# A change to a kernel

A Trainium2 kernel in raw Bass. Each change is traced through the code before it is run; then its result is given, and at the end why.

## The inputs

From the reference program:

~~~python
kernel_name = 'mk_xattn_ffn_d2_seqx_r8_c3dc7c'
~~~

The reference program's inputs, by name, type and shape:

~~~text
x: float32 [8, 128, 512]
ctx_4096: float32 [8, 128, 512]
L0_xattn_Wq: float32 [1536, 512]
L0_xattn_Wk: float32 [384, 512]
L0_xattn_Wv: float32 [384, 512]
L0_xattn_Wo: float32 [512, 1536]
L0_ffn_gate_w: float32 [512, 8]
L0_ffn_up_w: float32 [512, 1024]
L0_ffn_down_w: float32 [1024, 512]
L0_ffn_fc1_w: float32 [512, 256]
L0_ffn_fc2_w: float32 [256, 512]
L0_ffn_expert_w: float32 [256, 256]
L0_ffn_ln_gamma: float32 [512]
L0_ffn_ln_beta: float32 [512]
L1_xattn_Wq: float32 [512, 4096]
L1_xattn_bq: float32 [4096]
L1_xattn_Wkv: float32 [512, 2048]
L1_xattn_bkv: float32 [2048]
L1_xattn_Wo: float32 [4096, 512]
L1_xattn_bo: float32 [512]
L1_ffn_W: float32 [512, 512]
L1_ffn_b: float32 [512]
L1_ffn_A: float32 [512, 32]
L1_ffn_Bmat: float32 [32, 512]
L1_ffn_LiMEs: float32 [8, 32]
~~~

## The kernel

This version passes the check below. Parts that the changes do not touch are left out, as marked.

~~~python
from contextlib import ExitStack
import numpy as np
import concourse.bass as bass
from concourse import mybir
F32 = mybir.dt.float32
F32R = mybir.dt.float32r
ALU = mybir.AluOpType
ACT = mybir.ActivationFunctionType
AX = mybir.AxisListType
RMAX = bass.bass_isa.ReduceOp.max
P = 128
NB = 8
HID = 512
KT = HID // P
TOK = NB * P
HALF = TOK // 2
G = 4
NE = 8
RANK = 32
LN_EPS = 1e-5
class Attention:
    def __init__(self, name, kv_heads, hd, sources, bias, kv0, q0, o0):
        self.name, self.kv_heads, self.hd, self.sources, self.bias = name, kv_heads, hd, sources, bias
        self.kv0, self.q0, self.o0 = kv0, q0, o0
        self.keys = sources * P
        self.scale = float(1.0 / np.sqrt(hd))
        self.score_banks = self.keys * G // 512
        self.q_uses = G * 2
        self.kv_uses = sources * 4
        self.proj = self.q_uses + self.kv_uses
        self.evacs = self.proj // 2
        self.v_groups = sources
        self.double = sources == 1
# ... lines 34 to 46 left out
        self.bank = {use: order.index(use) % 4 for use in order}
    def proj_q(self, it, u):
        return self.kv_uses + it * self.proj + u + 1
    def proj_kv(self, it, u):
        return it * self.proj + u + 1
    def evac_q(self, it, u):
        return self.kv_uses // 2 + it * self.evacs + u // 2 + 1
    def evac_kv(self, it, u):
        return it * self.evacs + u // 2 + 1
    def wait_bank(self, pe, S, it, kind, n, q_drained=-1):
        first = self.order.index((kind, n))
        for at in range(first, first + (self.score_banks if kind == "s" else 1)):
            before, m = self.order[at - 4]
            if before == "q" and m > q_drained:
                pe.wait_ge(S.act_evac if m % 2 == 0 else S.dve_evac, self.evac_q(it, m))
            if before == "kv":
                pe.wait_ge(S.act_evac if m % 2 == 0 else S.dve_evac, self.evac_kv(it, m))
        before, m = self.order[at - 4]
        if before == "s":
            nth = m * self.score_banks + (at - 4 - self.order.index((before, m))) + 1
            pe.wait_ge(S.exp_done, it * (NB * self.score_banks) + nth)
class AttentionSems:
    def __init__(self, sem, prefix):
        self.proj_done = sem(f"{prefix}_proj_done")
        self.act_evac = sem(f"{prefix}_act_evac")
        self.dve_evac = sem(f"{prefix}_dve_evac")
        self.scores_done = sem(f"{prefix}_scores_done")
        self.max_raw = sem(f"{prefix}_max_raw")
        self.max_done = sem(f"{prefix}_max_done")
# ... lines 76 to 81 left out
        self.pv_done = sem(f"{prefix}_pv_done")
        self.o_hi_done = sem(f"{prefix}_o_hi_done")
        self.o_lo_done = sem(f"{prefix}_o_lo_done")
        self.y_done = sem(f"{prefix}_y_done")
        self.y_added = sem(f"{prefix}_y_added")
        self.vt_done = sem(f"{prefix}_vt_done")
        self.v_hi_done = sem(f"{prefix}_v_hi_done")
        self.v_lo_done = sem(f"{prefix}_v_lo_done")
class NormSems:
    def __init__(self, sem, prefix, bufs):
        self.bufs = bufs
        self.stat = sem(f"{prefix}_stat")
        self.var = sem(f"{prefix}_var")
        self.pool = sem(f"{prefix}_pool")
        self.rstd = sem(f"{prefix}_rstd")
        self.xn = sem(f"{prefix}_xn")
        self.t = sem(f"{prefix}_t")
        self.hi = sem(f"{prefix}_hi")
        self.lo = sem(f"{prefix}_lo")
# ... lines 101 to 140 left out
def build_program(nc, A, out):
# ... lines 142 to 144 left out
    EXPERT = L0.kv_heads
    UP = EXPERT + 1
    FC2 = L0.kv_heads
    DOWN = FC2 + 1
    F1_A = L1.kv0 + L1.kv_heads
    F1_W = L1.q0 + L1.kv_heads
    with ExitStack() as ctx:
        def sb(name, shape, dt=F32, stack=ctx):
            return stack.enter_context(nc.sbuf_tensor(name, shape, dt))
        def sem(name):
            return ctx.enter_context(nc.semaphore(name))
# ... lines 156 to 166 left out
        ident = sb("ident", [P, P])
# ... lines 168 to 175 left out
        neg_max_raw = sb("neg_max_raw", [P, 2, G])
        neg_max = sb("neg_max", [P, 2, G])
# ... lines 178 to 186 left out
            vT = sb("vT", [P, 2 * TOK], stack=st)
            prob = sb("prob", [P, 2, G * 2 * P], stack=st)
            pT_hi, pT_lo = sb("pT_hi", [P, 2, 512], F32R, st), sb("pT_lo", [P, 2, 512], F32R, st)
            v_hi, v_lo = sb("v_hi", [P, 16 * 96], F32R, st), sb("v_lo", [P, 16 * 96], F32R, st)
# ... lines 191 to 209 left out
            hd = sb("hd", [P, 2, NB, NE], stack=st)
# ... lines 211 to 215 left out
        work = ctx.enter_context(nc.psum_tensor("work", [P, 4, 512], F32))
        pt = ctx.enter_context(nc.psum_tensor("pt", [P, 2, 512], F32))
        ov = ctx.enter_context(nc.psum_tensor("ov", [P, 512], F32))
        yb = ctx.enter_context(nc.psum_tensor("yb", [P, 512], F32))
        y2 = [yb, ov]
        def o_buf(L, part, b):
            if L.double and b % 2:
                return (pT_hi, pT_lo)[part][:, 1, :].rearrange("p (g q) -> p g q", g=G)
            return (oT_hi, oT_lo)[part][:, :, :]
        def y_buf(L, b):
            return pt[:, 1, :] if L.double and b % 2 else yb[:, :]
        def xn_buf(n, b):
            if n.bufs == 2:
                return prob[:, b % 2, 0:HID] if n is N[0] else relu[:, b % 2, :]
            return vT[:, b % 4 * HID:(b % 4 + 1) * HID]
# ... lines 231 to 238 left out
        o_loaded, o_hi_done, o_lo_done = sem("o_loaded"), sem("o_hi_done"), sem("o_lo_done")
# ... lines 240 to 244 left out
        N = [NormSems(sem, f"ln{i}", 2 if i in (0, 2) else 4) for i in range(4)]
        NA = NormSems(sem, "ln_acc", NB)
# ... lines 247 to 251 left out
        def _(sp):
            def load(raw, src, loaded, lo_done, n):
                sp.wait_ge(lo_done, n)
                sp.dma_start(raw, src).then_inc(loaded, 16)
# ... lines 256 to 258 left out
            sp.dma_start(x[:, 0:4, :], A["x"][0:4].rearrange("b t d -> t b d")).then_inc(x_loaded[0], 16)
            sp.dma_start(ident[:, :], A["ident"]).then_inc(const_loaded, 16)
            sp.dma_start(gate_raw[:, :, :], A["gate"]).then_inc(const_loaded, 16)
            sp.dma_start(q_raw[:, 0:1536], A["l0_q"][0]).then_inc(q_loaded, 16)
# ... lines 263 to 288 left out
            load(q_raw[:, :], A["W"], q_loaded, q_lo_done, F1_W)
            sp.wait_ge(S1.scores_done, L1.kv_heads * NB)
            for dst, src in ((b_mat, "Bmat"), (limes, "LiMEs"), (limesT, "LiMEsT"), (b_bc, "b"), (odd_rows, "odd_rows")):
                sp.dma_start(dst[:, :], A[src]).then_inc(ffn1_loaded, 16)
# ... lines 293 to 297 left out
        def _(pe):
            def product(dst, pairs, first=True, last=True):
                n = len(pairs)
                for k, ((l_hi, l_lo), (r_hi, r_lo)) in enumerate(pairs):
                    pe.matmul(dst, l_hi, r_hi, start=first and k == 0, stop=False)
                    pe.matmul(dst, l_hi, r_lo, start=False, stop=False)
                    mm = pe.matmul(dst, l_lo, r_hi, start=False, stop=last and k == n - 1)
                return mm
            def weights(hi, lo, width, at, n):
                return [(hi[:, k * width + at:k * width + at + n], lo[:, k * width + at:k * width + at + n])
                        for k in range(KT)]
            def columns(hi, lo, at, n):
                return [(hi[:, k, at:at + n], lo[:, k, at:at + n]) for k in range(KT)]
            def project_kv(L, S, it, uses, bank_free=None):
                if uses[0] == 0:
                    pe.wait_ge(kv_lo_done, it + (L.kv0 + 1))
                for u in uses:
                    src, half, is_v = u // 4, u // 2 % 2, u % 2
                    hi, lo = (cT_hi, cT_lo) if src == 0 else (xT_hi, xT_lo)
                    if bank_free:
                        bank_free(u)
                    else:
                        L.wait_bank(pe, S, it - 1, "kv", u)
                    w = weights(kv_hi, kv_lo, 2 * L.hd, is_v * L.hd, L.hd)
                    product(work[0:L.hd, L.bank["kv", u], :], list(zip(w, columns(hi, lo, half * HALF, HALF))))\
                        .then_inc(S.proj_done, 1)
            def transpose_v(L, S, it):
                pe.wait_ge(S.dve_evac, L.evac_q(it, 1))
                for g in range(L.v_groups):
                    if g:
                        pe.wait_ge(S.v_lo_done, it * L.v_groups + g)
                    for j in range(8):
                        mm = pe.transpose(pt[:, j // 4, j % 4 * P:j % 4 * P + L.hd],
                                          vT[0:L.hd, (8 * g + j) * P:(8 * g + j + 1) * P], ident[0:L.hd, 0:L.hd])
                    mm.then_inc(S.vt_done, 1)
            def project_q(L, S, it, uses):
                for u in uses:
                    if u == 0:
                        pe.wait_ge(q_lo_done, it + (L.q0 + 1))
                    half, g = u // G, u % G
                    L.wait_bank(pe, S, it, "q", u)
                    w = weights(q_hi, q_lo, G * L.hd, g * L.hd, L.hd)
                    product(work[0:L.hd, L.bank["q", u], :], list(zip(w, columns(xT_hi, xT_lo, half * HALF, HALF))))\
                        .then_inc(S.proj_done, 1)
            def scores(L, S, it, b):
                if b % 4 == 0:
                    pe.wait_ge(S.act_evac, L.evac_q(it, 4 * (b // 4) + 2))
                    pe.wait_ge(S.dve_evac, L.evac_q(it, 4 * (b // 4) + 3))
                L.wait_bank(pe, S, it, "s", b, 4 * (b // 4) + 3)
                bank = L.bank["s", b]
                dst = work[:, bank:bank + L.score_banks, :].rearrange("p a (g k) -> p (a g) k", k=L.keys)
                for g in range(G):
                    mm = pe.matmul(dst[:, g, :], qT[0:L.hd, g, b * P:(b + 1) * P],
                                   kT[0:L.hd, b * L.keys:(b + 1) * L.keys], start=True, stop=True)
                mm.then_inc(S.scores_done, 1)
            def transpose_p(L, S, it, b):
                pe.wait_ge(S.norm_done, it * NB + (b + 1))
                if b == 0:
                    pe.wait_ge(S.v_lo_done, (it + 1) * L.v_groups)
                for c in range(L.sources):
                    for g in range(G):
                        mm = pe.transpose(pt[:, c, g * P:(g + 1) * P],
                                          prob[:, b % 2, g * L.keys + c * P:g * L.keys + (c + 1) * P],
                                          ident[:, :])
                mm.then_inc(S.pt_done, 1)
            def values(L, S, it, b):
                pe.wait_ge(S.pt_lo_done, it * NB + (b + 1))
                if b:
                    pe.wait_ge(S.o_lo_done, it * NB + b)
                pairs = []
                for c in range(L.sources):
                    at = (c * NB + b) * L.hd
                    pairs.append(((v_hi[:, at:at + L.hd], v_lo[:, at:at + L.hd]),
                                  (pT_hi[:, c, :], pT_lo[:, c, :])))
                product(ov[0:L.hd, :], pairs).then_inc(S.pv_done, 1)
            def output(L, S, it, b, heads=range(G)):
                if heads[0] == 0:
                    if b == 0:
                        pe.wait_ge(o_lo_done, it + (L.o0 + 1))
                    before = 2 if L.double else 1
                    if b >= before:
                        pe.wait_ge(S.y_added, it * NB + (b + 1 - before))
                    pe.wait_ge(S.o_lo_done, it * NB + (b + 1))
                mm = product(y_buf(L, b), [((o_buf(L, 0, b)[0:L.hd, g, :], o_buf(L, 1, b)[0:L.hd, g, :]),
                                            (o_hi[0:L.hd, g * HID:(g + 1) * HID], o_lo[0:L.hd, g * HID:(g + 1) * HID]))
                                           for g in heads], heads[0] == 0, heads[-1] == G - 1)
                if heads[-1] == G - 1:
                    mm.then_inc(S.y_done, 1)
            def attention_head(L, S, it, norm=None):
                project_q(L, S, it, range(4))
                transpose_v(L, S, it)
                for i in range(NB + 3):
                    if i < 2:
                        scores(L, S, it, i)
                        project_q(L, S, it, L.q_steps[i])
                    elif i == 2:
                        transpose_p(L, S, it, 0)
                        project_q(L, S, it, L.q_steps[2])
                        scores(L, S, it, 2)
                        values(L, S, it, 0)
                    elif i < NB:
                        if L.double:
                            transpose_p(L, S, it, i - 2)
                            output(L, S, it, i - 3, (0, 1))
                            scores(L, S, it, i)
                            values(L, S, it, i - 2)
                            output(L, S, it, i - 3, (2, 3))
                        else:
                            scores(L, S, it, i)
                            transpose_p(L, S, it, i - 2)
                            output(L, S, it, i - 3)
                            values(L, S, it, i - 2)
                    else:
                        if norm is None:
                            project_kv(L, S, it + 1, L.kv_steps[i - NB])
                        if i < NB + 2:
                            transpose_p(L, S, it, i - 2)
                        if norm is not None:
                            if i == NB:
                                pe.wait_ge(S.exp_done, (it + 1) * (NB * L.score_banks))
                            transpose_x(norm, 2 * (i - NB))
                            transpose_x(norm, 2 * (i - NB) + 1)
                        output(L, S, it, i - 3)
                        if i < NB + 2:
                            values(L, S, it, i - 2)
            def attention(L, S, norm):
                with pe.Fori(0, L.kv_heads - 1) as it:
                    attention_head(L, S, it)
                attention_head(L, S, L.kv_heads - 1, norm)
            def transpose_x(n, b, bank_free=None):
                pe.wait_ge(n.xn, b + 1)
                if bank_free:
                    bank_free()
                elif b >= 4:
                    pe.wait_ge(n.lo, b - 3)
                for k in range(KT):
                    mm = pe.transpose(work[:, b % 4, k * P:(k + 1) * P], xn_buf(n, b)[:, k * P:(k + 1) * P],
                                      ident[:, :])
                mm.then_inc(n.t, 1)
            def drained(n):
                pe.wait_ge(n.lo, NB)
# ... lines 439 to 442 left out
            for b in range(4):
                transpose_x(N[0], b, lambda: pe.wait_ge(S0.act_evac if b % 2 == 0 else S0.dve_evac,
                                                           L0.evac_kv(0, b)))
            pe.wait_ge(N[0].lo, 4)
            project_kv(L0, S0, 0, range(4, 6), lambda u: None)
            for b in range(4, 6):
                transpose_x(N[0], b, lambda: pe.wait_ge(S0.act_evac if b % 2 == 0 else S0.dve_evac,
                                                           L0.evac_kv(0, b)))
            for b in range(6, 8):
# ... lines 452 to 455 left out
            def fc1(half):
                pe.wait_ge(kv_lo_done, FC1 + 1)
                for m in range(2):
                    bank = 2 * half + m
                    pe.wait_ge(N[1].lo, 5 + bank)
                    product(work[:, bank, :], list(zip(weights(kv_hi, kv_lo, 256, m * P, P),
                                                       columns(xT_hi, xT_lo, half * HALF, HALF)))).then_inc(f0.lin, 1)
            def expert(half):
                pe.wait_ge(q_lo_done, EXPERT + 1)
                pe.wait_ge(f0.lin_lo, 4 * half + 2)
                for m in range(2):
                    product(work[:, 2 * half + m, :],
                            [((q_hi[:, k * 256 + m * P:k * 256 + (m + 1) * P],
                               q_lo[:, k * 256 + m * P:k * 256 + (m + 1) * P]),
                              (h_hi[:, k, half * HALF:(half + 1) * HALF], h_lo[:, k, half * HALF:(half + 1) * HALF]))
                             for k in range(2)]).then_inc(f0.lin, 1)
# ... lines 472 to 478 left out
            for b in range(NB):
                mm = product(pt[:, 0, b * NE:(b + 1) * NE],
                             [((xT_hi[:, k, b * P:(b + 1) * P], xT_lo[:, k, b * P:(b + 1) * P]),
                               (gate_hi[:, k, :], gate_lo[:, k, :])) for k in range(KT)])
            mm.then_inc(f0.gate, 1)
            expert(1)
            pe.wait_ge(o_lo_done, FC2 + 1)
            for b in range(NB):
                pe.wait_ge(f0.lin_lo, 4 if b < 4 else 8)
                if b >= 2:
                    pe.wait_ge(f0.added, b - 1)
# ... lines 490 to 493 left out
            def mlp_half(hf):
# ... lines 495 to 502 left out
                for b in range(NB):
                    pe.wait_ge(f0.h_lo, hf * 8 + (4 if b < 4 else 8))
                    pe.wait_ge(f0.added, hf * 8 + (NB + b - 1))
                    product(y2[b % 2][:, :],
# ... lines 507 to 518 left out
            for b in range(4, NB):
                transpose_x(N[2], b, lambda: pe.wait_ge(S1.act_evac if b % 2 == 0 else S1.dve_evac,
                                                           L1.evac_kv(0, b - 4)))
            drained(N[2])
            attention(L1, S1, N[3])
            def z_half(half):
                pe.wait_ge(kv_lo_done, F1_A + 1)
                pe.wait_ge(N[3].lo, 5 if half == 0 else NB)
                product(work[0:RANK, half, :], list(zip(weights(kv_hi, kv_lo, RANK, 0, RANK),
                                                        columns(xT_hi, xT_lo, half * HALF, HALF)))).then_inc(f1.z, 1)
            def big_h(b):
                if b >= 2:
                    pe.wait_ge(f1.H_added, b - 1)
                product(y2[b % 2][:, :],
                        [((xT_hi[:, k, b * P:(b + 1) * P], xT_lo[:, k, b * P:(b + 1) * P]),
                          (q_hi[:, k * HID:(k + 1) * HID], q_lo[:, k * HID:(k + 1) * HID]))
                         for k in range(KT)]).then_inc(f1.H, 1)
            z_half(0)
            pe.wait_ge(q_lo_done, F1_W + 1)
            pe.wait_ge(S1.y_added, L1.kv_heads * NB)
            big_h(0)
            transpose_x(N[3], 6)
# ... lines 541 to 549 left out
            for b in range(NB):
                mm = pe.matmul(work[:, 3, b * NE:(b + 1) * NE], zT[:, b * P:(b + 1) * P], limesT[:, :],
                               start=True, stop=True)
            mm.then_inc(f1.small, 1)
            big_h(2)
            pe.wait_ge(f1.small_evac, 2)
            pe.matmul(pt[:, 0, 0:2 * NB * NE], odd_rows[:, :], hd_raw[:, :, :, :].rearrange("p a b e -> p (a b e)"),
                      start=True, stop=True).then_inc(f1.picked, 1)
            for b in range(3, NB):
                big_h(b)
            pe.wait_ge(f1.w, 1)
            for b in range(NB):
                mm = pe.transpose(work[0:NE, b // 4, b % 4 * P:(b % 4 + 1) * P], lg[5][:, b, :], ident[:, :])
            mm.then_inc(f1.wT, 1)
            pe.wait_ge(f1.wT_evac, 1)
            for half in range(2):
                mm = pe.matmul(work[0:RANK, 2 + half, :], limes[:, :], wT[:, half * HALF:(half + 1) * HALF],
                               start=True, stop=True)
            mm.then_inc(f1.pmix, 1)
            pe.wait_ge(f1.zp, 2)
            for b in range(NB):
# ... lines 571 to 577 left out
        def _(act):
            def split_hi(hi, raw, n, rows, loaded, done, in_use, at, value):
                act.wait_ge(loaded, at * 16 + 16)
                if in_use is not None:
                    act.wait_ge(in_use, value)
                act.activation(hi[0:rows, 0:n], raw[0:rows, 0:n], ACT.Copy).then_inc(done, 1)
            def copy_bias(at):
                act.wait_ge(kv_loaded, at * 16 + 16)
                act.activation(bias_now[:, 0:6], kv_raw[:, 1024:1030], ACT.Copy).then_inc(bias_copied, 1)
            def evac_projection(L, S, dst, bank, done, col):
                act.wait_ge(S.proj_done, done)
                if L.bias:
                    act.activation(dst, work[0:L.hd, bank, :], ACT.Identity, bias=bias_now[:, col:col + 1])\
                        .then_inc(S.act_evac, 1)
                else:
                    act.activation(dst, work[0:L.hd, bank, :], ACT.Copy).then_inc(S.act_evac, 1)
            def evac_kv(L, S, it, uses):
                for u in uses:
                    if u % 2 == 0:
                        src, half = u // 4, u // 2 % 2
                        dst = kT[0:L.hd, 0:NB * L.keys].rearrange("p (b s k) -> p b s k", b=NB, k=P)
                        evac_projection(L, S, dst[:, 4 * half:4 * half + 4, src, :], L.bank["kv", u],
                                        L.proj_kv(it, u), G)
            def evac_q(L, S, it, uses):
                for u in uses:
                    if u % 2 == 0:
                        half, g = u // G, u % G
                        evac_projection(L, S, qT[0:L.hd, g, half * HALF:(half + 1) * HALF], L.bank["q", u],
                                        L.proj_q(it, u), g)
            def evac_v(L, S, it):
                for g in range(L.v_groups):
                    act.wait_ge(S.vt_done, it * L.v_groups + (g + 1))
                    act.activation(v_hi[:, 8 * g * L.hd:8 * (g + 1) * L.hd].rearrange("p (j d) -> p j d", d=L.hd),
                                   pt[:, :, :].rearrange("p a (j d) -> p (a j) d", d=P)[:, :, 0:L.hd], ACT.Copy)\
                        .then_inc(S.v_hi_done, 1)
            def head(L, S, it, norm, next_kv, next_q):
                split_hi(o_hi, o_raw, 2048, L.hd, o_loaded, o_hi_done, S.proj_done, it + L.o0, L.proj_q(it, 0))
                evac_q(L, S, it, range(4))
                evac_v(L, S, it)
                for i in range(NB + 3):
                    if i >= NB and norm is None:
                        evac_kv(L, S, it + 1, L.kv_steps[i - NB])
                    b = i - 2
                    if 2 <= i < NB + 2:
                        act.wait_ge(S.pt_done, it * NB + (b + 1))
                        act.activation(pT_hi[:, 0:L.sources, :], pt[:, 0:L.sources, :], ACT.Copy)\
                            .then_inc(S.pt_hi_done, 1)
                    if i == 2:
                        evac_q(L, S, it, L.q_steps[2])
                    if i < NB:
                        act.wait_ge(S.max_done, it * NB + (i + 1))
                        bank = L.bank["s", i]
                        s = work[:, bank:bank + L.score_banks, :].rearrange("p a (g k) -> p (a g) k", k=L.keys)
                        for g in range(G):
                            e = act.activation(prob[:, i % 2, g * L.keys:(g + 1) * L.keys], s[:, g, :], ACT.Exp,
                                               bias=neg_max[:, i % 2, g:g + 1], scale=L.scale,
                                               accum_out=exp_sum[:, i % 2, g:g + 1])
                            if (g + 1) % (G // L.score_banks) == 0:
                                e.then_inc(S.exp_done, 1)
                    if i < 2:
                        evac_q(L, S, it, L.q_steps[i])
                    if norm is not None and 4 <= i < NB:
                        normalise_x(norm, i - 4, x[:, i - 4, :])
                    if norm is not None and i >= NB:
                        norm_hi(norm, 2 * (i - NB))
                        normalise_x(norm, i - 4, x[:, i - 4, :])
                        norm_hi(norm, 2 * (i - NB) + 1)
                    if 2 <= i < NB + 2:
                        act.wait_ge(S.pv_done, it * NB + (b + 1))
                        act.activation(o_buf(L, 0, b)[0:L.hd], ov[0:L.hd, :].rearrange("p (g q) -> p g q", g=G),
                                       ACT.Copy).then_inc(S.o_hi_done, 1)
                    if i == 3:
                        if L.bias and norm is None:
                            act.wait_ge(S.dve_evac, L.evac_q(it, L.q_uses - 1))
                            copy_bias(it + (L.kv0 + 1))
                        split_hi(kv_hi, kv_raw, next_kv, P, kv_loaded, kv_hi_done, S.proj_done,
                                 it + (L.kv0 + 1), L.proj_kv(it, L.kv_uses - 1))
                    if i == 5:
                        split_hi(q_hi, q_raw, next_q, P, q_loaded, q_hi_done, S.proj_done,
                                 it + (L.q0 + 1), L.proj_q(it, L.q_uses - 1))
            def attention(L, S, norm, next_kv, next_q, own_kv, own_q):
                with act.Fori(0, L.kv_heads - 1) as it:
                    head(L, S, it, None, own_kv, own_q)
                head(L, S, L.kv_heads - 1, norm, next_kv, next_q)
            def normalise_x(n, b, src, dst=None):
                act.wait_ge(n.rstd, b + 1)
                if dst is None:
                    if b >= n.bufs:
                        act.wait_ge(n.t, b - n.bufs + 1)
                    dst = xn_buf(n, b)
                act.activation(dst, src, ACT.Identity, bias=minus_mean[:, b:b + 1], scale=rstd[:, b:b + 1])\
                    .then_inc(n.xn, 1)
            def norm_hi(n, b):
                act.wait_ge(n.t, b + 1)
                act.activation(xT_hi[:, :, b * P:(b + 1) * P], work[:, b % 4, :].rearrange("p (k t) -> p k t", k=KT),
                               ACT.Copy).then_inc(n.hi, 1)
            split_hi(kv_hi, kv_raw, 768, P, kv_loaded, kv_hi_done, None, 0, 0)
            for k in range(KT):
                act.wait_ge(c_loaded[k], 16)
                act.activation(cT_hi[:, k, :], qT[:, k, :], ACT.Copy).then_inc(c_hi_done, 1)
            act.wait_ge(const_loaded, 32)
            act.activation(gate_hi[:, :, :], gate_raw[:, :, :], ACT.Copy).then_inc(f0.gate_split_hi, 1)
            for b in range(2):
                normalise_x(N[0], b, x[:, b, :])
# ... lines 682 to 694 left out
            def lin_hi(w):
                half, which, m = w // 4, w // 2 % 2, w % 2
                act.wait_ge(f0.lin, w + 1)
                act.activation(h_hi[:, 2 * which + m, half * HALF:(half + 1) * HALF], work[:, 2 * half + m, :], ACT.Copy)\
                    .then_inc(f0.lin_hi, 1)
# ... lines 700 to 708 left out
            def square_hi(hf, u):
                half, m = u // 4, u % 4
                act.wait_ge(f0.sq, hf * 8 + (u + 1))
                act.activation(h_hi[:, m, half * HALF:(half + 1) * HALF], h_f[:, u % 2, :], ACT.Copy)\
                    .then_inc(f0.h_hi, 1)
            def mlp_half(hf):
                for u in range(8):
                    act.wait_ge(f0.up, hf * 8 + (u + 1))
                    act.activation(relu[:, u % 2, :], work[:, u % 4, :], ACT.Relu).then_inc(f0.relu, 1)
                    if u:
                        square_hi(hf, u - 1)
                square_hi(hf, 7)
# ... lines 721 to 745 left out
            act.wait_ge(f1.dve, 13 + NB + 1)
            act.activation(lg[4][:, :, :], lg[3][:, :, :], ACT.Exp, scale=-2.0).then_inc(f1.exp, 1)
        @block.gpsimd
        def _(pool):
            def split_lo(lo, raw, hi, n, rows, hi_done, done, at):
                pool.wait_ge(hi_done, at + 1)
                pool.tensor_tensor(lo[0:rows, 0:n], raw[0:rows, 0:n], hi[0:rows, 0:n].bitcast(F32), ALU.subtract)\
                    .then_inc(done, 1)
            def normalise(L, S, it, b):
                pool.wait_ge(S.rcp_done, it * NB + (b + 1))
                p = prob[:, b % 2, 0:G * L.keys].rearrange("p (g k) -> p g k", g=G)
                pool.tensor_tensor(p, p, exp_rcp[:, b % 2, :].unsqueeze(2).broadcast_to([P, G, L.keys]), ALU.mult)\
                    .then_inc(S.norm_done, 1)
            def head(L, S, it, next_kv, next_q, norm=None):
                split_lo(o_lo, o_raw, o_hi, 2048, L.hd, o_hi_done, o_lo_done, it + L.o0)
                for b in range(NB):
                    normalise(L, S, it, b)
                    if norm is not None and b >= 4:
                        rstd_of(norm, b - 4)
                    if b == 3:
                        split_lo(kv_lo, kv_raw, kv_hi, next_kv, P, kv_hi_done, kv_lo_done, it + (L.kv0 + 1))
                    if b == 5:
                        split_lo(q_lo, q_raw, q_hi, next_q, P, q_hi_done, q_lo_done, it + (L.q0 + 1))
                if norm is not None:
                    for b in range(4, NB):
                        rstd_of(norm, b)
            def attention(L, S, norm, next_kv, next_q, own_kv, own_q):
                with pool.Fori(0, L.kv_heads - 1) as it:
                    head(L, S, it, own_kv, own_q)
                head(L, S, L.kv_heads - 1, next_kv, next_q, norm)
            def rstd_of(n, b):
                at = slice(b, b + 1)
                pool.wait_ge(n.var, b + 1)
                pool.tensor_tensor(rstd[:, at], var_eps[:, at], minus_half[:, :], ALU.pow).then_inc(n.pool, 1)
                pool.wait_ge(n.pool, 2 * b + 1)
                pool.tensor_tensor(minus_mean[:, at], mean_var[:, b, 0:1], rstd[:, at], ALU.mult).then_inc(n.pool, 1)
                pool.wait_ge(n.pool, 2 * b + 2)
                pool.tensor_tensor(minus_mean[:, at], minus_mean[:, at], minus_one[:, :], ALU.mult).then_inc(n.rstd, 1)
            pool.memset(minus_half[:, :], -0.5).then_inc(pool_set, 1)
            pool.memset(minus_one[:, :], -1.0).then_inc(pool_set, 1)
# ... lines 786 to 805 left out
            def mlp_half(hf):
                for u in range(8):
                    pool.wait_ge(f0.relu, hf * 8 + (u + 1))
                    if hf or u >= 2:
                        pool.wait_ge(f0.h_lo, hf * 8 + (u - 1))
                    pool.tensor_tensor(h_f[:, u % 2, :], relu[:, u % 2, :], relu[:, u % 2, :], ALU.mult)\
                        .then_inc(f0.sq, 1)
# ... lines 813 to 818 left out
            for j in range(NB + 2):
                if j < NB:
                    rstd_of(NA, j)
                if 1 <= j < NB + 1:
                    b = j - 1
                    pool.wait_ge(NA.xn, b + 1)
                    pool.tensor_tensor(acc[:, b, :], acc[:, b, :], gamma[:, :], ALU.mult).then_inc(f0.scaled, 1)
                    pool.wait_ge(f0.scaled, b + 1)
                    pool.wait_ge(f0.beta_added, b + 1)
# ... lines 828 to 842 left out
        def _(dve):
            def evac_projection(L, S, dst, bank, done, col):
                dve.wait_ge(S.proj_done, done)
                if L.bias:
                    dve.tensor_scalar(dst, work[0:L.hd, bank, :], bias_now[:, col:col + 1], None, ALU.add)\
                        .then_inc(S.dve_evac, 1)
                else:
                    dve.tensor_copy(dst, work[0:L.hd, bank, :]).then_inc(S.dve_evac, 1)
            def evac_kv(L, S, it, uses):
                for u in uses:
                    if u % 2 == 1:
                        at = u // 4 * TOK + u // 2 % 2 * HALF
                        evac_projection(L, S, vT[0:L.hd, at:at + HALF], L.bank["kv", u], L.proj_kv(it, u), G + 1)
            def evac_q(L, S, it, uses):
                for u in uses:
                    if u % 2 == 1:
                        half, g = u // G, u % G
                        evac_projection(L, S, qT[0:L.hd, g, half * HALF:(half + 1) * HALF], L.bank["q", u],
                                        L.proj_q(it, u), g)
            def evac_v(L, S, it):
                for g in range(L.v_groups):
                    dve.wait_ge(S.v_hi_done, it * L.v_groups + (g + 1))
                    at = slice(8 * g * L.hd, 8 * (g + 1) * L.hd)
                    dve.tensor_tensor(v_lo[:, at].rearrange("p (j d) -> p j d", d=L.hd),
                                      pt[:, :, :].rearrange("p a (j d) -> p (a j) d", d=P)[:, :, 0:L.hd],
                                      v_hi[:, at].bitcast(F32).rearrange("p (j d) -> p j d", d=L.hd),
                                      ALU.subtract).then_inc(S.v_lo_done, 1)
            def add_y(L, S, it, b):
                dve.wait_ge(S.y_done, it * NB + (b + 1))
                dve.tensor_tensor(x[:, b, :], x[:, b, :], y_buf(L, b), ALU.add).then_inc(S.y_added, 1)
            def head(L, S, it, norm=None):
                evac_q(L, S, it, range(4))
                evac_v(L, S, it)
                for i in range(NB + 3):
                    b = i - 2
                    if i >= NB and norm is None:
                        evac_kv(L, S, it + 1, L.kv_steps[i - NB])
                    if L.double and 2 <= i < NB + 2:
                        pT_lower(L, S, it, b)
                    if i == 2:
                        evac_q(L, S, it, L.q_steps[2])
                    if i < NB:
                        dve.wait_ge(S.scores_done, it * NB + (i + 1))
                        bank = L.bank["s", i]
                        s = work[:, bank:bank + L.score_banks, :].rearrange("p a (g k) -> p (a g) k", k=L.keys)
                        dve.tensor_reduce(neg_max_raw[:, i % 2, :], s, AX.X, ALU.max, negate=True)\
                            .then_inc(S.max_raw, 1)
                        dve.wait_ge(S.max_raw, it * NB + (i + 1))
                        dve.tensor_scalar(neg_max[:, i % 2, :], neg_max_raw[:, i % 2, :], L.scale, None, ALU.mult)\
                            .then_inc(S.max_done, 1)
                    if not L.double and 2 <= i < NB + 2:
                        pT_lower(L, S, it, b)
                    if i < NB:
                        dve.wait_ge(S.exp_done, it * (NB * L.score_banks) + (i + 1) * L.score_banks)
                        dve.reciprocal(exp_rcp[:, i % 2, :], exp_sum[:, i % 2, :]).then_inc(S.rcp_done, 1)
                    if i < 2:
                        evac_q(L, S, it, L.q_steps[i])
                    if L.double and 2 <= i < NB + 2:
                        oT_lower(L, S, it, b)
                    if norm is not None and i >= NB:
                        norm_lo(norm, 2 * (i - NB))
                        norm_lo(norm, 2 * (i - NB) + 1)
                    if i >= 3:
                        add_y(L, S, it, i - 3)
                        if norm is not None:
                            dve.wait_ge(S.y_added, it * NB + (i - 2))
                            statistics(norm, x, i - 3)
                    if not L.double and 2 <= i < NB + 2:
                        oT_lower(L, S, it, b)
            def pT_lower(L, S, it, b):
                dve.wait_ge(S.pt_hi_done, it * NB + (b + 1))
                dve.tensor_tensor(pT_lo[:, 0:L.sources, :], pt[:, 0:L.sources, :],
                                  pT_hi[:, 0:L.sources, :].bitcast(F32), ALU.subtract).then_inc(S.pt_lo_done, 1)
            def oT_lower(L, S, it, b):
                dve.wait_ge(S.o_hi_done, it * NB + (b + 1))
                dve.tensor_tensor(o_buf(L, 1, b)[0:L.hd], ov[0:L.hd, :].rearrange("p (g q) -> p g q", g=G),
                                  o_buf(L, 0, b)[0:L.hd].bitcast(F32), ALU.subtract).then_inc(S.o_lo_done, 1)
            def attention(L, S, norm):
                with dve.Fori(0, L.kv_heads - 1) as it:
                    head(L, S, it)
                head(L, S, L.kv_heads - 1, norm)
            def statistics(n, src, b):
                dve.bn_stats(stats[:, b, :], src[:, b, :]).then_inc(n.stat, 1)
                dve.wait_ge(n.stat, 2 * b + 1)
                dve.bn_aggr(mean_var[:, b, :], stats[:, b, :]).then_inc(n.stat, 1)
                dve.wait_ge(n.stat, 2 * b + 2)
                dve.tensor_scalar(var_eps[:, b:b + 1], mean_var[:, b, 1:2], LN_EPS, None, ALU.add).then_inc(n.var, 1)
            def norm_lo(n, b):
                dve.wait_ge(n.hi, b + 1)
                dve.tensor_tensor(xT_lo[:, :, b * P:(b + 1) * P], work[:, b % 4, :].rearrange("p (k t) -> p k t", k=KT),
                                  xT_hi[:, :, b * P:(b + 1) * P].bitcast(F32), ALU.subtract).then_inc(n.lo, 1)
            for k in range(2):
                dve.wait_ge(c_hi_done, k + 1)
# ... lines 936 to 950 left out
            def lin_lo(w):
                half, which, m = w // 4, w // 2 % 2, w % 2
                dve.wait_ge(f0.lin_hi, w + 1)
                at = (slice(None), 2 * which + m, slice(half * HALF, (half + 1) * HALF))
                dve.tensor_tensor(h_lo[at], work[:, 2 * half + m, :], h_hi[at].bitcast(F32), ALU.subtract)\
                    .then_inc(f0.lin_lo, 1)
# ... lines 957 to 963 left out
            for b in range(NB):
                dve.max(top8[:, b, :], pt[:, 0, b * NE:(b + 1) * NE]).then_inc(f0.route_top, 1)
            dve.wait_ge(f0.route_top, NB)
            dve.tensor_tensor(route[:, :], top8[:, :, 0], top8[:, :, 1], ALU.add).then_inc(f0.route, 1)
# ... lines 968 to 974 left out
            def square_lo(hf, u):
                half, m = u // 4, u % 4
                dve.wait_ge(f0.h_hi, hf * 8 + (u + 1))
                at = (slice(None), m, slice(half * HALF, (half + 1) * HALF))
                dve.tensor_tensor(h_lo[at], h_f[:, u % 2, :], h_hi[at].bitcast(F32), ALU.subtract)\
                    .then_inc(f0.h_lo, 1)
            def add_down(hf, b):
                dve.wait_ge(f0.down, hf * 8 + (NB + b + 1))
                dve.wait_ge(f0.added, hf * 8 + (b + 1))
                dve.tensor_tensor(acc[:, b, :], acc[:, b, :], y2[b % 2][:, :], ALU.add).then_inc(f0.added, 1)
# ... lines 985 to 1006 left out
            def evac_z(half):
                dve.wait_ge(f1.z, half + 1)
                dve.tensor_copy(zT[:, half * HALF:(half + 1) * HALF], work[0:RANK, half, :]).then_inc(f1.z_evac, 1)
            def add_h(b):
                dve.wait_ge(f1.H, b + 1)
                dve.wait_ge(f1.b_added, b + 1)
                dve.tensor_tensor(x[:, b, :], x[:, b, :], y2[b % 2][:, :], ALU.add).then_inc(f1.H_added, 1)
# ... lines 1014 to 1028 left out
            both = pt[:, 0, 0:2 * NB * NE].rearrange("p (a e) -> p a e", a=2)
            dve.tensor_reduce(absmax[:, :], both, AX.X, ALU.max, apply_absolute_value=True).then_inc(f1.dve, 1)
            dve.tensor_copy(hd[:, :, :, :].rearrange("p a b e -> p (a b e)"), pt[:, 0, 0:2 * NB * NE]).then_inc(f1.dve, 1)
            add_h(2)
            step = [2]
            def chained(ins):
                ins.then_inc(f1.dve, 1)
                step[0] += 1
                dve.wait_ge(f1.dve, step[0])
            def per_row(r):
                return r[:, :].unsqueeze(2).broadcast_to([P, NB, NE])
# ... lines 1040 to 1067 left out
            chained(dve.reciprocal(row[2][:, :], row[1][:, :]))
            dve.tensor_tensor(lg[5][:, :, :], lg[2][:, :, :], per_row(row[2]), ALU.mult).then_inc(f1.w, 1)
            for b in range(5, NB):
                add_h(b)
            dve.wait_ge(f1.wT, 1)
            dve.tensor_copy(wT[:, :].rearrange("p (a t) -> p a t", a=2), work[0:NE, 0:2, :]).then_inc(f1.wT_evac, 1)
            dve.wait_ge(f1.pmix, 1)
            for half in range(2):
                at = slice(half * HALF, (half + 1) * HALF)
                dve.scalar_tensor_tensor(out=zp[:, at], in0=zT[:, at], scalar=0.5, in1=work[0:RANK, 2 + half, :],
                                         op0=ALU.mult, op1=ALU.mult).then_inc(f1.zp, 1)
            for b in range(NB):
                dve.wait_ge(f1.delta, b + 1)
# ... lines 1081 to 1083 left out
    def tiles(w):
        return w.reshape(-1, P, w.shape[-1]).transpose(1, 0, 2).reshape(P, -1)
    def rows(v):
        return np.broadcast_to(v, (P, v.shape[0]))
# ... lines 1088 to 1117 left out
def kernel(**inputs):
    import concourse.bacc as bacc
    from concourse.bass_utils import run_bass_kernel_spmd
    nc = bacc.Bacc("TRN2", target_bir_lowering=False, num_devices=1)
    arrays = laid_out({n: np.asarray(v) for n, v in inputs.items()})
    aps = {n: nc.dram_tensor(f"in_{n}", v.shape, mybir.dt.from_np(v.dtype), kind="ExternalInput").ap()
           for n, v in arrays.items()}
    out = nc.dram_tensor("out_0", (NB, P, HID), F32, kind="ExternalOutput").ap()
    build_program(nc, aps, out)
    result = run_bass_kernel_spmd(nc, [{f"in_{n}": v for n, v in arrays.items()}], core_ids=[0])
    return result.results[0]["out_0"]
~~~

## The check

Each version is built for the chip and then run in the instruction-level simulator with its race detector on. The run must end, and the outputs must be finite and agree with the reference within bounds. A version can fail by a data race, a semaphore race, a deadlock, NaN or inf, wrong values, a read of memory that it has not written, or a refusal by the build. The simulator fills memory that was never written with NaN and refuses most reads of bytes that still belong to an earlier tile.

## Change 1, to the kernel above

~~~diff
--- before.py
+++ after.py
@@ -321,15 +321,17 @@
                     w = weights(kv_hi, kv_lo, 2 * L.hd, is_v * L.hd, L.hd)
                     product(work[0:L.hd, L.bank["kv", u], :], list(zip(w, columns(hi, lo, half * HALF, HALF))))\
                         .then_inc(S.proj_done, 1)
-            def transpose_v(L, S, it):
-                pe.wait_ge(S.dve_evac, L.evac_q(it, 1))
-                for g in range(L.v_groups):
-                    if g:
-                        pe.wait_ge(S.v_lo_done, it * L.v_groups + g)
-                    for j in range(8):
-                        mm = pe.transpose(pt[:, j // 4, j % 4 * P:j % 4 * P + L.hd],
-                                          vT[0:L.hd, (8 * g + j) * P:(8 * g + j + 1) * P], ident[0:L.hd, 0:L.hd])
-                    mm.then_inc(S.vt_done, 1)
+            def transpose_v(L, S, it, g):
+                if g:
+                    pe.wait_ge(S.v_lo_done, it * L.v_groups + g)
+                elif L.double:
+                    pe.wait_ge(S.dve_evac, L.evac_q(it, 1))
+                else:
+                    pe.wait_ge(S.dve_evac, L.evac_kv(it, L.kv_uses - 1))
+                for j in range(8):
+                    mm = pe.transpose(pt[:, j // 4, j % 4 * P:j % 4 * P + L.hd],
+                                      vT[0:L.hd, (8 * g + j) * P:(8 * g + j + 1) * P], ident[0:L.hd, 0:L.hd])
+                mm.then_inc(S.vt_done, 1)
             def project_q(L, S, it, uses):
                 for u in uses:
                     if u == 0:
@@ -384,8 +386,11 @@
                 if heads[-1] == G - 1:
                     mm.then_inc(S.y_done, 1)
             def attention_head(L, S, it, norm=None):
-                project_q(L, S, it, range(4))
-                transpose_v(L, S, it)
+                project_q(L, S, it, range(2))
+                if L.v_groups == 2:
+                    transpose_v(L, S, it, 0)
+                project_q(L, S, it, range(2, 4))
+                transpose_v(L, S, it, L.v_groups - 1)
                 for i in range(NB + 3):
                     if i < 2:
                         scores(L, S, it, i)
@@ -604,16 +609,22 @@
                         half, g = u // G, u % G
                         evac_projection(L, S, qT[0:L.hd, g, half * HALF:(half + 1) * HALF], L.bank["q", u],
                                         L.proj_q(it, u), g)
-            def evac_v(L, S, it):
-                for g in range(L.v_groups):
-                    act.wait_ge(S.vt_done, it * L.v_groups + (g + 1))
-                    act.activation(v_hi[:, 8 * g * L.hd:8 * (g + 1) * L.hd].rearrange("p (j d) -> p j d", d=L.hd),
-                                   pt[:, :, :].rearrange("p a (j d) -> p (a j) d", d=P)[:, :, 0:L.hd], ACT.Copy)\
-                        .then_inc(S.v_hi_done, 1)
+            def evac_v(L, S, it, g):
+                act.wait_ge(S.vt_done, it * L.v_groups + (g + 1))
+                act.activation(v_hi[:, 8 * g * L.hd:8 * (g + 1) * L.hd].rearrange("p (j d) -> p j d", d=L.hd),
+                               pt[:, :, :].rearrange("p a (j d) -> p (a j) d", d=P)[:, :, 0:L.hd], ACT.Copy)\
+                    .then_inc(S.v_hi_done, 1)
+            def oT_upper(L, S, it, b):
+                act.wait_ge(S.pv_done, it * NB + (b + 1))
+                act.activation(o_buf(L, 0, b)[0:L.hd], ov[0:L.hd, :].rearrange("p (g q) -> p g q", g=G),
+                               ACT.Copy).then_inc(S.o_hi_done, 1)
             def head(L, S, it, norm, next_kv, next_q):
                 split_hi(o_hi, o_raw, 2048, L.hd, o_loaded, o_hi_done, S.proj_done, it + L.o0, L.proj_q(it, 0))
-                evac_q(L, S, it, range(4))
-                evac_v(L, S, it)
+                evac_q(L, S, it, range(2))
+                if L.v_groups == 2:
+                    evac_v(L, S, it, 0)
+                evac_q(L, S, it, range(2, 4))
+                evac_v(L, S, it, L.v_groups - 1)
                 for i in range(NB + 3):
                     if i >= NB and norm is None:
                         evac_kv(L, S, it + 1, L.kv_steps[i - NB])
@@ -624,6 +635,8 @@
                             .then_inc(S.pt_hi_done, 1)
                     if i == 2:
                         evac_q(L, S, it, L.q_steps[2])
+                    if L.double and 3 <= i < NB:
+                        oT_upper(L, S, it, b)
                     if i < NB:
                         act.wait_ge(S.max_done, it * NB + (i + 1))
                         bank = L.bank["s", i]
@@ -642,17 +655,15 @@
                         norm_hi(norm, 2 * (i - NB))
                         normalise_x(norm, i - 4, x[:, i - 4, :])
                         norm_hi(norm, 2 * (i - NB) + 1)
-                    if 2 <= i < NB + 2:
-                        act.wait_ge(S.pv_done, it * NB + (b + 1))
-                        act.activation(o_buf(L, 0, b)[0:L.hd], ov[0:L.hd, :].rearrange("p (g q) -> p g q", g=G),
-                                       ACT.Copy).then_inc(S.o_hi_done, 1)
+                    if i in (2, NB, NB + 1) or not L.double and 3 <= i < NB:
+                        oT_upper(L, S, it, b)
                     if i == 3:
                         if L.bias and norm is None:
                             act.wait_ge(S.dve_evac, L.evac_q(it, L.q_uses - 1))
                             copy_bias(it + (L.kv0 + 1))
                         split_hi(kv_hi, kv_raw, next_kv, P, kv_loaded, kv_hi_done, S.proj_done,
                                  it + (L.kv0 + 1), L.proj_kv(it, L.kv_uses - 1))
-                    if i == 5:
+                    if i == (8 if norm is None else 5):
                         split_hi(q_hi, q_raw, next_q, P, q_loaded, q_hi_done, S.proj_done,
                                  it + (L.q0 + 1), L.proj_q(it, L.q_uses - 1))
             def attention(L, S, norm, next_kv, next_q, own_kv, own_q):
@@ -764,7 +775,7 @@
                         rstd_of(norm, b - 4)
                     if b == 3:
                         split_lo(kv_lo, kv_raw, kv_hi, next_kv, P, kv_hi_done, kv_lo_done, it + (L.kv0 + 1))
-                    if b == 5:
+                    if b == (7 if norm is None else 5):
                         split_lo(q_lo, q_raw, q_hi, next_q, P, q_hi_done, q_lo_done, it + (L.q0 + 1))
                 if norm is not None:
                     for b in range(4, NB):
@@ -859,56 +870,64 @@
                         half, g = u // G, u % G
                         evac_projection(L, S, qT[0:L.hd, g, half * HALF:(half + 1) * HALF], L.bank["q", u],
                                         L.proj_q(it, u), g)
-            def evac_v(L, S, it):
-                for g in range(L.v_groups):
-                    dve.wait_ge(S.v_hi_done, it * L.v_groups + (g + 1))
-                    at = slice(8 * g * L.hd, 8 * (g + 1) * L.hd)
-                    dve.tensor_tensor(v_lo[:, at].rearrange("p (j d) -> p j d", d=L.hd),
-                                      pt[:, :, :].rearrange("p a (j d) -> p (a j) d", d=P)[:, :, 0:L.hd],
-                                      v_hi[:, at].bitcast(F32).rearrange("p (j d) -> p j d", d=L.hd),
-                                      ALU.subtract).then_inc(S.v_lo_done, 1)
+            def evac_v(L, S, it, g):
+                dve.wait_ge(S.v_hi_done, it * L.v_groups + (g + 1))
+                at = slice(8 * g * L.hd, 8 * (g + 1) * L.hd)
+                dve.tensor_tensor(v_lo[:, at].rearrange("p (j d) -> p j d", d=L.hd),
+                                  pt[:, :, :].rearrange("p a (j d) -> p (a j) d", d=P)[:, :, 0:L.hd],
+                                  v_hi[:, at].bitcast(F32).rearrange("p (j d) -> p j d", d=L.hd),
+                                  ALU.subtract).then_inc(S.v_lo_done, 1)
             def add_y(L, S, it, b):
                 dve.wait_ge(S.y_done, it * NB + (b + 1))
                 dve.tensor_tensor(x[:, b, :], x[:, b, :], y_buf(L, b), ALU.add).then_inc(S.y_added, 1)
             def head(L, S, it, norm=None):
-                evac_q(L, S, it, range(4))
-                evac_v(L, S, it)
+                evac_q(L, S, it, range(2))
+                if L.v_groups == 2:
+                    evac_v(L, S, it, 0)
+                evac_q(L, S, it, range(2, 4))
+                evac_v(L, S, it, L.v_groups - 1)
                 for i in range(NB + 3):
                     b = i - 2
                     if i >= NB and norm is None:
                         evac_kv(L, S, it + 1, L.kv_steps[i - NB])
-                    if L.double and 2 <= i < NB + 2:
+                    if i == 2 or L.double and 3 <= i < NB + 2:
                         pT_lower(L, S, it, b)
                     if i == 2:
                         evac_q(L, S, it, L.q_steps[2])
                     if i < NB:
-                        dve.wait_ge(S.scores_done, it * NB + (i + 1))
-                        bank = L.bank["s", i]
-                        s = work[:, bank:bank + L.score_banks, :].rearrange("p a (g k) -> p (a g) k", k=L.keys)
-                        dve.tensor_reduce(neg_max_raw[:, i % 2, :], s, AX.X, ALU.max, negate=True)\
-                            .then_inc(S.max_raw, 1)
-                        dve.wait_ge(S.max_raw, it * NB + (i + 1))
-                        dve.tensor_scalar(neg_max[:, i % 2, :], neg_max_raw[:, i % 2, :], L.scale, None, ALU.mult)\
-                            .then_inc(S.max_done, 1)
-                    if not L.double and 2 <= i < NB + 2:
+                        negative_max(L, S, it, i)
+                    if not L.double and 3 <= i < NB + 2:
                         pT_lower(L, S, it, b)
+                    if L.double and 2 <= i < NB + 2:
+                        oT_lower(L, S, it, b)
+                    if L.double and i >= 3:
+                        add_share(L, S, it, i - 3, norm)
                     if i < NB:
                         dve.wait_ge(S.exp_done, it * (NB * L.score_banks) + (i + 1) * L.score_banks)
                         dve.reciprocal(exp_rcp[:, i % 2, :], exp_sum[:, i % 2, :]).then_inc(S.rcp_done, 1)
                     if i < 2:
                         evac_q(L, S, it, L.q_steps[i])
-                    if L.double and 2 <= i < NB + 2:
-                        oT_lower(L, S, it, b)
                     if norm is not None and i >= NB:
                         norm_lo(norm, 2 * (i - NB))
                         norm_lo(norm, 2 * (i - NB) + 1)
-                    if i >= 3:
-                        add_y(L, S, it, i - 3)
-                        if norm is not None:
-                            dve.wait_ge(S.y_added, it * NB + (i - 2))
-                            statistics(norm, x, i - 3)
+                    if not L.double and i >= 3:
+                        add_share(L, S, it, i - 3, norm)
                     if not L.double and 2 <= i < NB + 2:
                         oT_lower(L, S, it, b)
+            def negative_max(L, S, it, b):
+                dve.wait_ge(S.scores_done, it * NB + (b + 1))
+                bank = L.bank["s", b]
+                s = work[:, bank:bank + L.score_banks, :].rearrange("p a (g k) -> p (a g) k", k=L.keys)
+                dve.tensor_reduce(neg_max_raw[:, b % 2, :], s, AX.X, ALU.max, negate=True)\
+                    .then_inc(S.max_raw, 1)
+                dve.wait_ge(S.max_raw, it * NB + (b + 1))
+                dve.tensor_scalar(neg_max[:, b % 2, :], neg_max_raw[:, b % 2, :], L.scale, None, ALU.mult)\
+                    .then_inc(S.max_done, 1)
+            def add_share(L, S, it, b, norm):
+                add_y(L, S, it, b)
+                if norm is not None:
+                    dve.wait_ge(S.y_added, it * NB + (b + 1))
+                    statistics(norm, x, b)
             def pT_lower(L, S, it, b):
                 dve.wait_ge(S.pt_hi_done, it * NB + (b + 1))
                 dve.tensor_tensor(pT_lo[:, 0:L.sources, :], pt[:, 0:L.sources, :],
~~~

### Trace

**1. Diff walk.**
- PE `transpose_v` takes `g`. For g=0 without `double` it waits `evac_kv(it, kv_uses-1)` instead of `evac_q(it, 1)`. It touches pt banks 0 and 1, vT, vt_done.
- PE `attention_head`: q0, q1, V group 0 (only if v_groups is 2), q2, q3, last V group.
- ACT: `evac_v` per group, same interleave; v_hi, v_hi_done.
- ACT: `oT_upper` factored out; for `double` with i=3..7 it runs before the exps; ov, o_buf, o_hi_done.
- ACT: q `split_hi` moves from i=5 to i=8 when norm is None; Pool's `split_lo` moves from b=5 to b=7.
- DVE: `evac_v` per group; `pT_lower(0)` is early for both layers; for `double`, `oT_lower` and `add_share` go before the reciprocal and before `norm_lo`.
- DVE: `negative_max` and `add_share` are the old bodies under new names.

**2. Layer shapes.** L0 projects kv uses 4 and 5 from xT before its attention, so sources=2, kv_uses=8, proj=16, evacs=8, v_groups=2, not `double`. L1 waits `evac_kv(0, b-4)` for four uses: sources=1, kv_uses=4, proj=12, evacs=6, `double`. The computation of `order` is left out.

**3. Is vT complete when L0's g=0 transposes start?** Group 0 reads vT columns 0..1023, written by DVE uses 1 and 3. The wait is `it*8 + 7//2 + 1`: 4 for it=0, 12 for it=1. DVE's increments run four kv then four q per head, so 4 is reached by use 7, after uses 1, 3 and 5. Head 1 has 8 earlier plus 4, giving 12. Group 1 reads columns 1024..2047 (uses 5 and 7), covered by the same wait.

**4. Did the old `evac_q(it, 1)` wait also protect pt?** The last readers of pt in head it-1 of L0 are ACT's pT_hi(7) and DVE's pT_lower(7). PE `values(7)` executes `pe.wait_ge(S.pt_lo_done, it * NB + (b + 1))`, and pT_lower itself waits pt_hi_done. PE has therefore seen both reads end. L0 never puts y in pt, since `y_buf` gives yb there. In L1, y(7) lies in pt bank 1; there the branch keeps `evac_q(it, 1)`, whose DVE copy follows add_share(7) of the previous head in the strict FIFO queue.

**5. V groups, run by hand for L0, it=0.** PE: q0, q1, T(0) → vt_done 1, q2, q3, wait v_lo_done≥1, T(1) → 2. ACT: evac q0, evac_v0 on vt_done≥1, evac q2, evac_v1 on ≥2. DVE: evac q1, evac_v0 on v_hi_done≥1, evac q3, evac_v1 on ≥2. PE's q2 and q3 waits name bank uses four places back, hence kv or q evacuations earlier in both queues. No cycle appears. T(1) overwrites pt only after v_lo_done 1, which follows both reads of group 0. For it=1 the thresholds are 3 and 4. Old v_hi and v_lo are read by values(7) of head 0, whose matmuls precede T(0) on PE, and TensorE completes matmuls in program order. L1 calls only g=0, with vt_done thresholds it+1. `transpose_p(0)` waits `(it + 1) * L.v_groups`, so pt is free for it.

**6. Is each `oT_upper` issued once?** In L1, i=2, 8, 9 come from the tuple and 3..7 from the early place. In L0, 2, 8, 9 plus 3..7 come late. That is eight per head for both.

**7. Can ACT's early wait on pv_done block L1?** At i=3, PE does transpose_p(1), output(0) heads 0 and 1, scores(3), values(1), output(0) heads 2 and 3. transpose_p(1) needs norm_done 2, so rcp(1), done at DVE step 1. output(0) needs o_lo_done 1: DVE step 2 runs oT_lower(0) on o_hi_done 1, and ACT does that after exp(2), whose max_done DVE has already given. scores(3) can name only earlier exps or q evacuations. values(1) needs pt_lo_done 2, from DVE step 3's first action. Then ACT's oT_upper(1), exp(3) and DVE's oT_lower(1), add_share(0), rcp(3) all proceed. At i=6: output(3) needs y_added 2 more than the head's base, from add_share(1) in step 4, and o_lo_done 4, from step 5. values(4) needs o_lo_done 4. Step i=7 is the same shifted by one.

**8. Are the shared buffers safe after that move?** oT_upper(b) overwrites the buffer of output(b-2). It waits pv_done b+1; values(b) is on PE at step b+2, and output(b-2) ended at step b+1. For odd b the buffer is `pT_hi[:, 1, :]`, while L1's pT_hi copy covers only `0:L.sources`, index 0. ov is rewritten by values(b+1) only after o_lo_done b+1. add_share(b) reads yb or pt bank 1; ACT meanwhile reads pt bank 0, ov or a work bank.

**9. Does the delayed reciprocal break exp_sum, exp_rcp or neg_max?** exp(i) needs max_done i+1, after rcp(i-2) in DVE's queue. rcp(i) follows exp(i), which follows pt_done i-1 and so norm_done i-1: Pool has finished with exp_rcp's slot. negative_max(i) follows the exp_done wait for i-2. `dve.wait_ge(S.max_raw, ...)` survives.

**10. L1's final head, i=8..10.** At 8 PE does transpose_p(6), x tiles 0 and 1, output(5), values(6). ACT does pT_hi(6), norm_hi(0), normalise(4), norm_hi(1), oT_upper(6). normalise(4) needs statistics(4), in DVE step 7. Pool reaches rstd_of(4) after normalise(7), fed by rcp(7). DVE's oT_lower(6) and add_share(5) now precede norm_lo(0), but tiles 0 to 3 carry no n.lo wait. At 9, normalise(5) uses statistics(5) from step 8. At 10, tiles 4 and 5 need n.lo 1 and 2, given in step 8; add_share(7) waits for output(7), which follows them. The order closes. `add_share` retains the y_added wait before bn_stats.

**11. pT_lower(0) before evac_q in L0.** It waits pt_hi_done; ACT's first action at i=2 supplies that once transpose_p(0) runs, and this PE instruction precedes the step-2 projections. Since i=2 is excluded from the later branch, there is no duplicate.

**12. Late q split.** ACT at the end of i=8 waits proj_done `kv_uses + it*proj + 8`, long reached. Pool does normalise(7), then waits q_hi_done; norm_done 8 is already out, so PE step 9 does not depend on it. ACT's evac_kv at 8 needs kv_lo_done from Pool's b=3 split. Next-head project_q waits q_lo_done, which ACT step 8 and Pool supply without needing that head. Each head still increments both counts once, and Pool's order kv, q, next o agrees with ACT's. SP's loop of loads is left out, so a load of o or kv queued behind q's cannot be examined.

**13. Copy_bias.** Where it applies, it waits DVE's last evac_q, in step 2 at the latest; DVE reaches that without ACT's step 3.

**14. Weighing.** No printed line yields a race, cycle or missing write. The riskiest new access is the early write of pt by L0's group 0 transposes, closed by `pe.wait_ge(S.pt_lo_done, ...)` in `values(7)`, with vT closed by the new evac_kv wait. The residual doubt is a deadlock through the unseen SP loads. The forecast is a pass.

Verdict before the run: it passes the check (chance of passing: 88 in 100).

### Result

The version passed the check.

## Why change 1 passed

A near version deadlocked:

~~~text
DeadlockException: Deadlock detected!
simulate(): machine quiescent with 27 timeline(s) still parked — deadlock:
  core 0 I-3246: parked on SemWait { wait: SyncWait { sync_type: semaphore, id: 134, ant_name: Some("L0_pt_done"), wait_mode: sem_ge_reg, wait_value: None, wait_reg: Some("Activation_tmp_3217") }, receive_overhead_ns: 8 }
  core 0 I-3958: parked on SemWait { wait: SyncWait { sync_type: semaphore, id: 114, ant_name: Some("q_hi_done"), wait_mode: sem_ge_reg, wait_value: None, wait_reg: Some("Pool_tmp_3945") }, receive_overhead_ns: 35 }
[cut]
~~~

From that version to this one:

~~~diff
--- before.py
+++ after.py
@@ -776,5 +776,5 @@
                     if b == 3:
                         split_lo(kv_lo, kv_raw, kv_hi, next_kv, P, kv_hi_done, kv_lo_done, it + (L.kv0 + 1))
-                    if b == 5:
+                    if b == (7 if norm is None else 5):
                         split_lo(q_lo, q_raw, q_hi, next_q, P, q_hi_done, q_lo_done, it + (L.q0 + 1))
                 if norm is not None:
~~~

In L0's looped heads ACT splits the q weights at the end of i=8, after its wait for `pt_done` 7. That count needs PE's `transpose_p(6)`, which waits for `norm_done` 7, an increment of Pool's `normalise(6)`. Pool therefore must not wait for `q_hi_done` before `normalise(6)`. The line `if b == (7 if norm is None else 5):` places the wait after `normalise(7)`, so `norm_done` 8 is already supplied (counts within the head).

The near version kept `if b == 5:`. Pool then stops in `split_lo` after `normalise(5)`. PE lacks `norm_done` 7, ACT lacks `pt_done` 7, and ACT never reaches the split that increments `q_hi_done`: a cycle. The message shows both ends: an Activation register waiting on `L0_pt_done` and a Pool register waiting on `q_hi_done`. PE's park is in the cut part, so that link is read from the code. In the kernel before the change ACT split at i=5, where it needs only `pt_done` 4, hence `normalise(3)`, so Pool's b=5 was safe.

The deciding rule comes from the code: each engine meets its waits in program order, so a wait must not stand ahead of the work that its producer needs.

On a chip. No chip run of this version is shown, and a pass in the simulator leaves that open.

The trace in hindsight. The forecast was right. Step 12 decided it: Pool does `normalise(7)` first and "norm_done 8 is already out", which removes the cycle. It did not spell out ACT's own dependence at i=8 on `pt_done` 7, the link on which the near version stuck, and step 14 ranked the pt write as riskiest instead. Steps 5 and 7 rested on the left-out computation of `order`, in "four places back" and "can name only earlier exps". Step 12 left the SP load order open. The pass settles these doubts for the simulated run only.

To carry over. When a split's first half moves later on one engine, check that the engine doing the second half has already issued everything the first engine waits for before its new position.
